# A change to a kernel

A Trainium2 kernel in Tile. Each change is traced through the code before it is run; then its result is given, and at the end why.

## The inputs

From the reference program:

~~~python
kernel_name = 'mk_xattn_seq_d1_seqx_r2_da25b8'
~~~

The reference program's inputs, by name, type and shape:

~~~text
x: float32 [4, 2048, 512]
ctx_1024: float32 [4, 77, 512]
mask_BxSxS2_bk1: bool [4, 2048, 77]
L0_xattn_wq: float32 [512, 512]
L0_xattn_wk: float32 [512, 512]
L0_xattn_wv: float32 [512, 512]
L0_xattn_wo: float32 [512, 512]
L0_xattn_gamma: float32 [512]
L0_xattn_beta: float32 [512]
~~~

## The kernel

This version passes the check below.

~~~python
import contextlib
from contextlib import ExitStack
import concourse.bass as bass
import concourse.tile as tile
from concourse import mybir
from concourse._compat import with_exitstack
F32 = mybir.dt.float32
F32R = mybir.dt.float32r
BF16 = mybir.dt.bfloat16
U8 = mybir.dt.uint8
AF = mybir.ActivationFunctionType
ALU = mybir.AluOpType
AX = mybir.AxisListType
PSUM = bass.MemoryType.PSUM
P = 128
D = 512
H = 16
HD = 32
NK = 77
TAIL_K = 19
NK2 = NK + TAIL_K
NP = H // 2
PW = 160
GH = 4
NG = H // GH
HEADS = [GH * g + j for j in range(GH) for g in range(NG)]
NC_D = D // P
BLK = 256
GRP = 2 * BLK
MASKED = -3.0e38
EPS = 1.0e-5
WARM = 8
NPB = 3
KSCALE = 1.0 / HD**0.5
LATE = 48
CUT = 27
HALVES = [slice(0, D // 2), slice(D // 2, D)]
ORDER = """
S54 T54.3 i31 e54.3 T54.0 O49 q58 e54.0 k47 T54.2 T54.1 +49 t53 S55 T55.0 T55.1 Q59 f47 x50 x52 T55.3 e54.2 T55.2
e54.1 j31 r54 n54 O48 q59 s49 P26.9s +48 S56 e55.0 P26.4s e55.2 e55.1 e55.3 T56.1 T56.0 P26.6g P26.0s V25 T56.2 x51
r55 a25.0 a25.1 t54 e56.1 S57 e56.2 T56.3 T57.2 Q62 P26.2g P26.8s n55 e56.3 T57.1 Q60 t55 u49 b25.0 e56.0 P26.3g Q63
e57.1 p49 e57.2 T57.3 T57.0 r56 w47 s48 b25.1 P26.5s x59 e57.3 x53 S58 P26.10s P26.7g P27.7g q62 e57.0 k46 n56 q60
P27.0s q63 u48 p48 T58.1 T58.2 P26.1s P27.1s P26.11s T58.3 e58.1 r57 t56 P27.11s n57 Q61 P27.6s f46 e58.2 T58.0 V26
q61 a26.1 t57 a26.0 x55 f48 e58.0 S59 P27.2s T59.2 P27.5s e58.3 T59.3 e59.3 P27.3s P28.4g P27.8s T59.0 O51 b26.0
P28.11g T59.1 P27.9s +51 P28.6g r58 e59.2 P28.5g O50 P27.10s b26.1 s51 e59.1 P27.4s n58 S60 Y0 u51 +50 P28.0s x57
e59.0 P28.7g P28.10s V27 T60.0 T60.1 a27.0 T60.2 a27.1 T60.3 e60.1 r59 t58 w46 P28.3s P28.9s S61 n59 O52 P28.1s
e60.3 b27.0 s50 T61.0 T61.3 t59 f49 u50 e61.0 e61.3 T61.2 b27.1 T61.1 O53 P28.8s P29.1g P29.9g e61.2 O54 S62 +52
e61.1 +53 s52 x54 r61 P28.2s V28 +54 P29.7g e60.2 x62 T62.1 T62.2 O55 p50 n61 e60.0 T62.3 x56 P29.4s r60 n60 T62.0
t61 v51 M0 P29.8s a28.0 a28.1 b28.1 b28.0 f50 t60 +55 O57 e62.2 P29.6s e62.1 P29.5s P29.10s +57 P30.6g P29.3s
P29.11s k51 P29.2s P29.0s P30.10s P30.1s e62.0 e62.3 u52 v52 S63 V29 P30.2s T63.0 P30.9s P30.5g s53 P30.7g P30.11a
s55 T63.1 r62 a29.1 P30.4s T63.3 P30.0s e63.0 P30.3s n62 b29.1 T63.2 O56 a29.0 b29.0 e63.1 I54 u53 e63.3 P30.8s s57
h63.0 y55 t62 +56 f51 O59 u55 e63.2 x58 O58 x60 k52 m63.0 y54 V30 h63.1 m63.1 I56 U62.7s U62.6s +59 J56 a30.1 u56
U62.4s U62.8s R63.0 U62.9s x61 U62.11s s59 y57 a30.0 u57 +58 u59 b30.1 b30.0 U62.5s z57 R63.1 y53 J54 R63.3 U62.1s
U62.0a R63.2 w48 E63.0a f52 w51 s58 U62.10s O60 U62.3s +60 w50 O61 U62.2a w52 y58 X63 M1 z53 E63.1a v56 v59 s60 z55
+61 y60 E63.2a u54 W62 u58 k56 E63.3a w49 w57 u60 z54 k59 c62 w54 I61 J61 W63 f56 z58 c63 d62 y61 w53 z60 w55 u61
f59 O62 w56 d63 z61 +62 s62 y62 w58 w61 w59 O63 u62 s63 z62 w60 y63 u63 w62 z63 w63
"""
@with_exitstack
def xattn_layernorm(
    ctx: ExitStack,
    tc: tile.TileContext,
    x: bass.AP,
    xT: bass.AP,
    xT0: bass.AP,
    ctxT: bass.AP,
    mask: bass.AP,
    wq: bass.AP,
    wk: bass.AP,
    wv: bass.AP,
    wo: bass.AP,
    gamma: bass.AP,
    beta: bass.AP,
    out: bass.AP,
):
    nc = tc.nc
    NB = mask.shape[0]
    TPB = mask.shape[2]
    NT = NB * TPB
    NBLK = NT // 2
    ctx.enter_context(tc.manual_schedule())
    const = ctx.enter_context(tc.tile_pool(name="const", bufs=1))
    sb = ctx.enter_context(tc.tile_pool(name="sb", bufs=2))
    ps = ctx.enter_context(tc.tile_pool(name="ps", bufs=8, space=PSUM))
    ring, kept, rows, summed = [], set(), {}, set()
    def bank(name):
        while len(ring) % 8 in kept:
            ring.append(ring[-8])
        ring.append(ring[-8] if kept else ps.tile([P, 512], F32, tag="mm", name=name))
        return ring[-1]
    def keep(k):
        rows[k] = bank(f"row_{k}")
        kept.add((len(ring) - 1) % 8)
        nc.scalar.copy(rows[k], (gam, bet)[k])
    const.tile([P, 96], F32, name="pad")
    wqh = const.tile([P, NC_D, D], F32R, name="wqh")
    wql = const.tile([P, NC_D, D], F32R, name="wql")
    woh = const.tile([P, NC_D, D], F32R, name="woh")
    wol = const.tile([P, NC_D, D], F32R, name="wol")
    kct = const.tile([P, NG, NB, NK2], F32, name="kct")
    vsb = const.tile([NK2, NB, D], F32, name="vsb")
    gam = const.tile([P, D], F32, name="gam")
    bet = const.tile([P, D], F32, name="bet")
    small = const.tile([P, 128], F32, name="small")
    ident = const.tile([P, D // 2], F32, name="ident")
    warm = ident.bitcast(BF16)
    ident = ident[:, :P]
    unit = ident.bitcast(F32R)
    mhalf, mneg, gates = small[:, 0:2], small[:, 2:4], small[:, 4:5]
    last_st = small[:, 8:20].rearrange("p (n s) -> p n s", n=2)
    pbuf = [const.tile([P, NP, PW], F32, name=f"pbuf{i}") for i in range(NPB)]
    vm = small[:NK2, 64:128].rearrange("p (a r) -> p a r", a=2)
    stage_a = sb.tile([P, 2, NC_D, D], F32, tag="PT", name="stage_a")
    stage_b = sb.tile([P, 2, NC_D, D], F32, tag="PT", name="stage_b")
    ctx_f = sb.tile([P, NC_D, NB, NK2], F32, tag="B0", bufs=1, name="ctx_f")
    ctx_h = sb.tile([P, NC_D, NB, P], F32R, tag="B1", bufs=1, name="ctx_h")
    wvh = [sb.tile([P, D], F32R, tag="o", bufs=8, name=f"wvh{c}") for c in range(NC_D)]
    wv2 = [sb.tile([P, 2, D], F32R, tag=t, name=f"wvl{t}") for t in ("AH", "AL")]
    wvl = [wv2[c // 2][:, c % 2] for c in range(NC_D)]
    ctx_2 = [sb.tile([P, 2, NB, P], F32R, tag=t, name=f"ctx_l{t}") for t in ("AH", "AL")]
    ctx_s = [[ctx_h[:, c], ctx_2[c // 2][:, c % 2]] for c in range(NC_D)]
    def wview(w, c):
        return w[c * P : (c + 1) * P, :]
    def split(hi, lo, src):
        nc.scalar.copy(hi, src)
        nc.vector.tensor_tensor(lo, src, hi.bitcast(F32), ALU.subtract)
    def slot(h):
        g, j = divmod(h, GH)
        return 2 * (NG * (j // 2) + g) + j % 2
    def keys_of(h):
        return slice(TAIL_K, NK2) if h % 2 == 0 else slice(0, NK)
    fx, gx, qd, qp, bat, pts = {}, {}, {}, {}, {}, {}
    scs, nmax, sums, bts, at, pas = {}, {}, {}, {}, {}, {}
    od, pos, mvs, rns, vd, ris, ends, flips = {}, {}, {}, {}, {}, {}, {}, {}
    def load_xT(g, c):
        fx[g, c] = sb.tile([P, 2, GRP], F32, tag="xtf", name=f"xtf_{g}_{c}")
        nc.sync.dma_start(fx[g, c], xT[g, :, c : c + 2])
    def cast_xT(g, c):
        if g not in gx:
            gx[g] = [sb.tile([P, NC_D, GRP], F32R, tag=t, name=f"{t}_{g}") for t in ("xth", "xtl")]
        nc.scalar.copy(gx[g][0][:, c : c + 2], fx[g, c])
    def split_xT(g, c):
        h, l = (a[:, c : c + 2] for a in gx[g])
        nc.gpsimd.tensor_tensor(l, fx.pop((g, c)), h.bitcast(F32), ALU.subtract)
    def q_rows(pq, m, g, rs):
        h, l = gx[g]
        n = 0
        for c in range(NC_D):
            for w, r in ((wqh, h), (wqh, l), (wql, h)):
                nc.tensor.matmul(pq, w[:, c, m * P : (m + 1) * P], r[:, c, rs], start=(n == 0), stop=(n == 11))
                n += 1
    def q_visit(g, m):
        if g not in qd:
            qd[g] = sb.tile([P, NG, GRP], F32, tag="q", name=f"q_{g}")
        pq = qp[g, m] = bank(f"pq_{g}_{m}")
        if g:
            q_rows(pq, m, g, slice(0, GRP))
        else:
            for i in range(2):
                q_rows(pq[:, i * BLK : (i + 1) * BLK], m + i, 0, slice(BLK, GRP))
    def q_evac(g, m):
        pq = qp.pop((g, m))
        if g:
            nc.vector.tensor_copy(qd[g][:, m, :], pq)
        else:
            nc.vector.tensor_copy(qd[0][:, m : m + 2, BLK:], pq.rearrange("p (m r) -> p m r", m=2))
    def keys_part(pks, m, cs):
        for c in cs:
            n = 0
            for w, i in ((woh, 0), (woh, 1), (wol, 0)):
                nc.tensor.matmul(
                    pks[m][:, : NB * (NK + 1)],
                    w[:, c, m * P : (m + 1) * P],
                    ctx_s[c][i][:, :, : NK + 1],
                    start=(c == 0 and n == 0),
                    stop=(c == NC_D - 1 and n == 2),
                )
                n += 1
    def keys_evac(pks, m):
        for i, eng in ((m, nc.scalar), (m + 1, nc.vector)):
            pk = pks[i][:, : NB * (NK + 1)].rearrange("p (b k) -> p b k", b=NB)[:, :, :NK]
            for dst, src in ((kct[:, i, :, TAIL_K:], pk), (kct[:, i, :, :TAIL_K], pk[:, :, NK - TAIL_K :])):
                if eng is nc.scalar:
                    eng.activation(dst, src, AF.Copy, scale=KSCALE)
                else:
                    eng.tensor_scalar(dst, src, KSCALE, None, ALU.mult)
    def value_rows():
        vi = sb.tile([NK2, 2, 32], F32, tag="o", bufs=8, name="vi")
        for q0 in range(0, NK2, 32):
            for a, (z0, z1) in enumerate(((NK, NK2), (NK - TAIL_K, NK))):
                nc.vector.memset(vi[q0 : q0 + 32, a], 1.0)
                lo, hi = max(z0, q0), min(z1, q0 + 32)
                if lo < hi:
                    nc.vector.memset(vi[q0 : q0 + 32, a, lo - q0 : hi - q0], 0.0)
        nc.vector.transpose(vm, vi)
    def deal_last():
        for a in (ctx_h, *ctx_2):
            dealt = a[:, :, NB - 1, :NK2].rearrange("p c (r k) -> p c r k", k=32)
            nc.scalar.copy(a[:, :, : NB - 1, NK2:], dealt.bitcast(F32))
    def values(r):
        pv = bank(f"pv_{r}")
        n = 0
        for c in range(NC_D):
            for i, v in ((0, wvh), (0, wvl), (1, wvh)):
                nc.tensor.matmul(pv, ctx_s[c][i][:, r, :], v[c], start=(n == 0), stop=(n == 11))
                n += 1
        vd[r] = pv
    def values_evac(r):
        pv = vd.pop(r)
        for b, p0, k0, n in ((r, 0, 0, NK2), (NB - 1, NK2, 32 * r, 32)):
            src, dst = (a.rearrange("p (q a d) -> p q a d", a=2, d=HD) for a in (pv[p0 : p0 + n], vsb[k0 : k0 + n, b]))
            rows_of = vm[k0 : k0 + n, :, 0][:, None, :, None].to_broadcast((n, NP, 2, HD))
            nc.vector.tensor_tensor(dst, src, rows_of, ALU.mult)
    def load_wv():
        for c in range(NC_D):
            nc.sync.dma_start(stage_b[:, 0, c], wview(wv, c))
            nc.gpsimd.dma_start(wvh[c], wview(wv, c))
    def gate(src):
        nc.gpsimd.tensor_copy(gates, src)
    def split_wv():
        for c in range(NC_D):
            nc.vector.tensor_tensor(wvl[c], stage_b[:, 0, c], wvh[c].bitcast(F32), ALU.subtract)
    def load_wo():
        for c in range(NC_D):
            nc.sync.dma_start(stage_b[:, 1, c], wview(wo, c))
        nc.gpsimd.dma_start(woh, wo.rearrange("(c p) e -> p c e", p=P))
        nc.sync.dma_start(gam, gamma.to_broadcast((P, D)))
        nc.sync.dma_start(bet, beta.to_broadcast((P, D)))
    def split_wo(c):
        nc.gpsimd.tensor_tensor(wol[:, c], stage_b[:, 1, c], woh[:, c].bitcast(F32), ALU.subtract)
    def load_mask(b):
        m8 = sb.tile([P, TPB, NK], U8, tag="m8", bufs=1, name=f"m8_{b}")
        nc.sync.dma_start(m8, mask[b])
        mb = sb.tile([P, TPB, NK2], BF16, tag="mb", name=f"mb_{b}")
        nz = sb.tile([P, TPB], F32, tag="nz", name=f"nz_{b}")
        bat[b] = (mb, nz, m8)
    def mask_bias(b, ts=slice(0, TPB)):
        mb, nz, m8 = bat[b]
        nc.vector.tensor_scalar(mb[:, ts, TAIL_K:], m8[:, ts], MASKED, None, ALU.mult)
        nc.vector.tensor_scalar(mb[:, ts, :TAIL_K], m8[:, ts, NK - TAIL_K :], MASKED, None, ALU.mult)
    def mask_min(b):
        mb, nz, m8 = bat[b]
        nc.vector.tensor_reduce(nz, m8, AX.X, ALU.min)
    def mask_nan(b):
        nz = bat[b][1]
        nc.vector.tensor_scalar(nz, nz, 3.0e38, 10.0, ALU.mult, ALU.mult)
        nc.vector.tensor_scalar(nz, nz, 0.0, EPS, ALU.mult, ALU.add)
    def scores(t):
        qs = qd[t // 4]
        nmax[t] = sb.tile([P, H], F32, tag="nm", bufs=3, name=f"nm_{t}")
        sums[t] = sb.tile([P, H], F32, tag="sum", bufs=3, name=f"sum_{t}")
        sc = scs[t] = [bank(f"sc_{t}_{j}") for j in range(GH)]
        for g in range(NG):
            for half in range(0, P, P // 2):
                for j in range(GH):
                    q = slice(HD * j, HD * (j + 1))
                    r0 = (t % 4) * P + half
                    nc.tensor.matmul(
                        sc[j][half : half + P // 2, g * NK : (g + 1) * NK],
                        qs[q, g, r0 : r0 + P // 2],
                        kct[q, g, t // TPB, keys_of(j)],
                        start=True,
                        stop=True,
                    )
    def maxima(t, lo, hi):
        pb = pbuf[t % NPB]
        mb = bat[t // TPB][0]
        nm = nmax[t]
        for h in HEADS[lo:hi]:
            g, j = divmod(h, GH)
            i = slot(h)
            nc.vector.tensor_tensor_reduce(
                pb[:, i // 2, (i % 2) * NK : (i % 2 + 1) * NK],
                scs[t][j][:, g * NK : (g + 1) * NK],
                mb[:, t % TPB, keys_of(h)],
                -1.0,
                3.0e38,
                ALU.add,
                ALU.min,
                accum_out=nm[:, i : i + 1],
            )
    def exps(t, lo, hi):
        pb = pbuf[t % NPB]
        for i in map(slot, HEADS[lo:hi]):
            p = pb[:, i // 2, (i % 2) * NK : (i % 2 + 1) * NK]
            nc.scalar.activation(
                p, p, AF.Exp, bias=nmax[t][:, i : i + 1], scale=-1.0, accum_out=sums[t][:, i : i + 1]
            )
    def recip(t):
        ris[t] = sb.tile([P, H], F32, tag="ri", bufs=3, name=f"ri_{t}")
        nc.vector.reciprocal(ris[t], sums[t])
    def normalise(t):
        pv = pbuf[t % NPB][:, :, : 2 * NK].rearrange("p q (a k) -> p q a k", a=2)
        rv = ris[t].rearrange("p (q a) -> p q a", a=2)[:, :, :, None]
        nc.gpsimd.tensor_tensor(pv, pv, rv.to_broadcast((P, NP, 2, NK)), ALU.mult)
    def half_view(ap, r):
        return ap[:, r * H // 2 : (r + 1) * H // 2]
    def recip_half(t, r):
        if t not in ris:
            ris[t] = sb.tile([P, H], F32, tag="ri", bufs=3, name=f"ri_{t}")
        nc.vector.reciprocal(half_view(ris[t], r), half_view(sums[t], r))
    def normalise_half(t, r):
        pv = pbuf[t % NPB][:, r * NG : (r + 1) * NG, : 2 * NK].rearrange("p q (a k) -> p q a k", a=2)
        rv = half_view(ris[t], r).rearrange("p (q a) -> p q a", a=2)[:, :, :, None]
        nc.gpsimd.tensor_tensor(pv, pv, rv.to_broadcast((P, NG, 2, NK)), ALU.mult)
    def transp(t):
        b, tt = divmod(t, 2)
        if b not in bts:
            bts[b] = sb.tile([P, 5, 2 * NP * 32], F32, tag=f"B{b % 2}", bufs=1, name=f"B_{b}")
        if b < NBLK - 1:
            bt = bts[b].rearrange("p c (q t r) -> p c q t r", q=NP, t=2)[:, :, :, tt, :]
        else:
            bt = bts[b].rearrange("p c (t q r) -> p c q t r", q=NP, t=2)[:, :, :, tt, :]
        nc.vector.transpose(
            bt.rearrange("p c q r -> p q c r"),
            pbuf[t % NPB].rearrange("p q (c r) -> p q c r", c=5),
        )
    def regroup_part(b, n, queue, cols=slice(0, 2 * NP * 32)):
        if b not in pts:
            pts[b] = sb.tile([P, 4, 2, 2 * NP * 32], F32, tag="PT", name=f"PT_{b}")
        c, i = divmod(n, 4)
        bt = bts[b][32 * i : 32 * i + 32, :, cols]
        src = bt[:, 2:3].to_broadcast((32, 2, cols.stop - cols.start)) if c == 2 else bt[:, c : c + 4 : 3]
        queue.dma_start(pts[b][32 * c : 32 * c + 32, i, :, cols], src)
    def regroup(b):
        for n in range(12):
            regroup_part(b, n, nc.sync)
    def regroup_tile(t, n, queue):
        tt = t % 2
        regroup_part(t // 2, n, queue, slice(tt * NP * 32, (tt + 1) * NP * 32))
    def flip(t, i):
        pr = flips[t, i] = bank(f"pr_{t}_{i}")
        for k in range(GH):
            q, a = divmod(GH * i + k, 2)
            nc.tensor.transpose(pr[:NK, k * P : (k + 1) * P], pbuf[t % NPB][:, q, a * NK : (a + 1) * NK], ident)
    def flipped(t):
        b, tt = divmod(t, 2)
        if b not in pts:
            pts[b] = sb.tile([P, 4, 2, 2 * NP * 32], F32, tag="PT", name=f"PT_{b}")
        return pts[b].rearrange("p i a (t x r) -> p (i a) t x r", t=2, r=P)[:NK, :, tt]
    def flip_evac(t, i, copy):
        rows_of = flips[t, i][:NK].rearrange("p (q a r) -> p q a r", q=2, a=2)
        copy(flipped(t)[:, 2 * i : 2 * i + 2], rows_of)
    def av(b):
        pt = pts[b].rearrange("p i a (q t r) -> p i a q t r", q=NP, t=2)
        for i in range(2):
            pas[b, i] = bank(f"pa_{b}_{i}")
        for g in range(NG):
            for j in range(GH):
                h = g * GH + j
                nc.tensor.matmul(
                    pas[b, g // 2][HD * j : HD * (j + 1), (g % 2) * BLK : (g % 2 + 1) * BLK],
                    vsb[:, 2 * b // TPB, HD * h : HD * (h + 1)],
                    pt[:NK2, :, h % 2, slot(h) // 2].rearrange("p i t r -> p t i r"),
                    start=True,
                    stop=True,
                )
    def av_flipped(t):
        b, tt = divmod(t, 2)
        pas[b, tt] = bank(f"pa_{b}_{tt}")
        turned = spare(NG - 1)[:NK]
        for g in range(NG):
            for j in range(GH):
                h = g * GH + j
                nc.tensor.matmul(
                    pas[b, tt][HD * j : HD * (j + 1), g * P : (g + 1) * P],
                    (turned if h % 2 else vsb[:NK, NB - 1])[:, HD * h : HD * (h + 1)],
                    flipped(t)[:, slot(h) // 2, slot(h) % 2],
                    start=True,
                    stop=True,
                )
    def av_tile(t):
        if (t, 0) in flips:
            av_flipped(t)
            return
        b, tt = divmod(t, 2)
        pt = pts[b].rearrange("p i a (t q r) -> p i a t q r", q=NP, t=2)
        pas[b, tt] = bank(f"pa_{b}_{tt}")
        for g in range(NG):
            for j in range(GH):
                h = g * GH + j
                nc.tensor.matmul(
                    pas[b, tt][HD * j : HD * (j + 1), g * P : (g + 1) * P],
                    vsb[:, t // TPB, HD * h : HD * (h + 1)],
                    pt[:NK2, :, h % 2, tt, slot(h) // 2],
                    start=True,
                    stop=True,
                )
    def at_part(b, k, i, by_tile):
        if by_tile:
            return at[b][k][:, :, i * P : (i + 1) * P], pas[b, i].rearrange("p (m r) -> p m r", m=NG)
        return at[b][k][:, 2 * i : 2 * i + 2], pas[b, i].rearrange("p (m r) -> p m r", m=2)
    def av_hi(b, i, by_tile=False):
        if b not in at:
            at[b] = [sb.tile([P, NG, BLK], F32R, tag=t, name=f"{t}_{b}") for t in ("AH", "AL")]
        nc.scalar.copy(*at_part(b, 0, i, by_tile))
    def av_lo(b, i, by_tile=False):
        hv, pv = at_part(b, 0, i, by_tile)
        nc.vector.tensor_tensor(at_part(b, 1, i, by_tile)[0], pv, hv.bitcast(F32), ALU.subtract)
    def place(t):
        if t < NT - 8:
            od[t] = sb.tile([P, D], F32, tag="o", bufs=8, name=f"o_{t}")
        elif t < NT - 4:
            if 0 not in ends:
                ends[0] = sb.tile([P, NC_D, GRP], F32R, tag="xth", name="o_end").bitcast(F32)
            od[t] = ends[0][:, t % 4]
        else:
            if t // 2 not in ends:
                ends[t // 2] = sb.tile([P, 2, GRP], F32, tag="xtf", name=f"o_end_{t}")
            od[t] = ends[t // 2][:, t % 2]
    def load_x(t):
        place(t)
        nc.sync.dma_start(od[t], x[t * P : (t + 1) * P, :])
    def resid(t):
        pos[t] = bank(f"po_{t}")
        if t < NT - 4:
            nc.tensor.matmul(pos[t], ident, od[t], start=True, stop=False)
            return
        place(t)
        for c in range(NC_D):
            for n, part in enumerate(gx[t // 4]):
                rows_t = part[:, c, t % 4 * P : (t % 4 + 1) * P]
                nc.tensor.matmul(pos[t][:, c * P : (c + 1) * P], rows_t, unit, start=(c == 0 and n == 0), stop=False)
    def o_proj(t):
        b, tt = divmod(t, 2)
        rs = slice(tt * P, tt * P + P)
        ah, al = at[b]
        first = t not in pos
        if first:
            pos[t] = bank(f"po_{t}")
        prods = [(n == 2, c, a, w) for c in range(NC_D) for n, (a, w) in enumerate(((ah, woh), (ah, wol), (al, woh)))]
        if t >= 2 * CUT:
            prods.sort(key=lambda p: p[0])
        halves = [slice(0, D)] if t < NT - 1 else HALVES
        for cols in halves:
            for n, (_, c, a, w) in enumerate(prods):
                go = first and n == 0 and cols.start == 0
                done = n == 11 and cols.stop == D
                nc.tensor.matmul(pos[t][:, cols], a[:, c, rs], w[:, c, cols], start=go, stop=done)
    def residual(t):
        nc.vector.tensor_tensor(od[t], pos.pop(t), od[t], ALU.add)
    def moments(t):
        b, tt = divmod(t, 2)
        st = sb.tile([P, 6], F32, tag="st", bufs=3, name=f"st_{t}")
        nc.vector.bn_stats(st, od[t])
        if tt == 0:
            mvs[b] = sb.tile([P, 2, 2], F32, tag="mv", bufs=3, name=f"mv_{b}")
            rns[b] = sb.tile([P, 2, 2], F32, tag="rn", bufs=3, name=f"rn_{b}")
        mv, rn = mvs[b], rns[b]
        nc.vector.bn_aggr(mv[:, tt, :], st)
        nz = bat[t // TPB][1]
        if tt == 1:
            k = (t - 1) % TPB
            nc.gpsimd.tensor_tensor(rn[:, 0, :], mv[:, :, 1], nz[:, k : k + 2], ALU.add)
            nc.gpsimd.tensor_tensor(rn[:, 0, :], rn[:, 0, :], mhalf, ALU.pow)
            nc.gpsimd.tensor_tensor(rn[:, 1, :], mv[:, :, 0], rn[:, 0, :], ALU.mult)
            nc.gpsimd.tensor_tensor(rn[:, 1, :], rn[:, 1, :], mneg, ALU.mult)
    def scale(t):
        o = od[t]
        tt = t % 2
        rn = rns[t // 2]
        nc.scalar.activation(o, o, AF.Identity, bias=rn[:, 1, tt : tt + 1], scale=rn[:, 0, tt : tt + 1])
    def affine(t):
        o = od[t]
        nc.gpsimd.tensor_tensor(o, o, gam, ALU.mult)
        nc.gpsimd.tensor_tensor(o, o, bet, ALU.add)
    def store(t):
        nc.sync.dma_start(out[t * P : (t + 1) * P, :], od.pop(t))
    def moments_one(t):
        if t < NT - 1:
            st = sb.tile([P, 6], F32, tag="st", bufs=3, name=f"st_{t}")
            nc.vector.bn_stats(st, pos.get(t, od[t]))
        else:
            st = last_st
            for n, cols in enumerate(HALVES):
                nc.vector.bn_stats(st[:, n], pos.get(t, od[t])[:, cols])
        mvs[t, 1] = sb.tile([P, 4], F32, tag="mvt", bufs=64 - LATE, name=f"mvt_{t}")
        nc.vector.bn_aggr(mvs[t, 1][:, :2], st)
    def spare(i):
        if "spare" not in ends:
            ends["spare"] = sb.tile([P, NG, GRP], F32, tag="q", name="spare")
        return ends["spare"][:, i]
    def turn_values():
        v = spare(NG - 1)
        nc.sync.dma_start(v[:TAIL_K], vsb[NK:, NB - 1])
        nc.sync.dma_start(v[TAIL_K:NK], vsb[: NK - TAIL_K, NB - 1])
    def act_mean(t):
        mvs[t, 1] = sb.tile([P, 4], F32, tag="mvt", bufs=64 - LATE, name=f"mvt_{t}")
        nc.scalar.activation(
            spare(t % (NG - 1)), pos.get(t, od[t]), AF.Identity, scale=1.0 / D, accum_out=mvs[t, 1][:, 0:1]
        )
    def act_squares(t):
        mv = mvs[t, 1]
        nc.scalar.activation(
            spare(t % (NG - 1)), pos.get(t, od[t]), AF.Square, bias=mv[:, 0:1], scale=-1.0, accum_out=mv[:, 1:2]
        )
        summed.add(t)
    def rsqrt_one(t):
        mv = mvs[t, 1]
        k = t % TPB
        eps = bat[t // TPB][1][:, k : k + 1]
        if t in summed:
            nc.gpsimd.tensor_scalar(mv[:, 2:3], mv[:, 1:2], 1.0 / D, eps, ALU.mult, ALU.add)
        else:
            nc.gpsimd.tensor_tensor(mv[:, 2:3], mv[:, 1:2], eps, ALU.add)
        nc.gpsimd.tensor_tensor(mv[:, 2:3], mv[:, 2:3], mhalf[:, :1], ALU.pow)
    def bias_one(t):
        mv = mvs[t, 1]
        nc.gpsimd.tensor_tensor(mv[:, 3:4], mv[:, 0:1], mv[:, 2:3], ALU.mult)
        nc.gpsimd.tensor_tensor(mv[:, 3:4], mv[:, 3:4], mneg[:, :1], ALU.mult)
    def scale_one(t):
        mv = mvs[t, 1]
        nc.scalar.activation(od[t], pos.pop(t, od[t]), AF.Identity, bias=mv[:, 3:4], scale=mv[:, 2:3])
    def pool_scale(t):
        mv = mvs[t, 1]
        nc.gpsimd.tensor_scalar(od[t], od[t], mv[:, 0:1], mv[:, 2:3], ALU.subtract, ALU.mult)
    def stretch(t):
        nc.scalar.activation(od[t], od[t], AF.Identity, scale=mvs[t, 1][:, 2:3])
    def shift(t):
        nc.gpsimd.tensor_tensor(od[t], od[t], bet, ALU.add)
    def centre(t):
        row = gam if t in pos else rows.get(0, gam)
        nc.vector.scalar_tensor_tensor(od[t], pos.pop(t, od[t]), mvs[t, 1][:, 0:1], row, ALU.subtract, ALU.mult)
    def finish_last(t):
        for cols, queue in zip(HALVES, (nc.sync, nc.scalar)):
            o = od[t][:, cols]
            nc.vector.scalar_tensor_tensor(o, o, mvs[t, 1][:, 2:3], rows.get(1, bet)[:, cols], ALU.mult, ALU.add)
            queue.dma_start(out[t * P : (t + 1) * P, cols], o)
    def finish(t):
        nc.vector.scalar_tensor_tensor(od[t], od[t], mvs[t, 1][:, 2:3], rows.get(1, bet), ALU.mult, ALU.add)
    nc.gpsimd.memset(ident[:, : P // 2], 0.0)
    nc.gpsimd.memset(mhalf, -0.5)
    nc.gpsimd.memset(mneg, -1.0)
    for pb in pbuf:
        nc.gpsimd.memset(pb[:, :, 2 * NK :], 0.0)
    pw = bank("pw")
    for i in range(WARM):
        nc.tensor.matmul(pw, warm[:, :P], warm[:, None, :P].to_broadcast((P, 4, P)), start=True, stop=True)
    for c in range(0, NC_D, 2):
        fx[0, c] = sb.tile([P, 2, GRP], F32, tag="xtf", name=f"xtf_0_{c}")
    gx[0] = [sb.tile([P, NC_D, GRP], F32R, tag=t, name=f"{t}_0") for t in ("xth", "xtl")]
    qd[0] = sb.tile([P, NG, GRP], F32, tag="q", name="q_0")
    x0h, x0l = (a[:, :, :BLK] for a in gx[0])
    f0 = {c: fx[0, c].rearrange("p c r -> p (c r)").rearrange("p (h c r) -> p h c r", h=2, c=2) for c in (0, 2)}
    for c in range(0, NC_D, 2):
        nc.sync.dma_start(f0[c][:, 0], xT0[0, :, c : c + 2])
        (nc.sync if c else nc.scalar).dma_start(stage_a[:, 0, c], wview(wq, c))
        nc.sync.dma_start(stage_a[:, 0, c + 1], wview(wq, c + 1))
    for c in range(NC_D):
        if c % 2 == 0:
            nc.sync.dma_start(ctx_f[:, c : c + 2], ctxT[:, c : c + 2])
        nc.sync.dma_start(stage_a[:, 1, c], wview(wk, c))
    load_mask(0)
    for c in range(0, NC_D, 2):
        nc.sync.dma_start(f0[c][:, 1], xT0[1, :, c : c + 2])
    value_rows()
    pq0 = [bank(f"pq_0_{m}") for m in range(NG)]
    for c in range(NC_D):
        if c == 0:
            nc.vector.tensor_copy(wqh[:, 0], stage_a[:, 0, 0])
        split(x0h[:, c], x0l[:, c], f0[c // 2 * 2][:, 0, c % 2])
        if c == 0:
            nc.vector.tensor_tensor(wql[:, 0], stage_a[:, 0, 0], wqh[:, 0].bitcast(F32), ALU.subtract)
        else:
            split(wqh[:, c], wql[:, c], stage_a[:, 0, c])
        for n, (w, r) in enumerate(((wqh, x0h), (wqh, x0l), (wql, x0h))):
            for m in range(NG):
                nc.tensor.matmul(
                    pq0[m][:, :BLK],
                    w[:, c, m * P : (m + 1) * P],
                    r[:, c, :],
                    start=(c == 0 and n == 0),
                    stop=(c == NC_D - 1 and n == 2),
                )
    for c in range(NC_D):
        split(ctx_s[c][0][:, :, :NK2], ctx_s[c][1][:, :, :NK2], ctx_f[:, c])
        split(woh[:, c], wol[:, c], stage_a[:, 1, c])
    for m in range(0, NG, 2):
        nc.scalar.copy(qd[0][:, m, :BLK], pq0[m][:, :BLK])
        nc.vector.tensor_copy(qd[0][:, m + 1, :BLK], pq0[m + 1][:, :BLK])
    pks = [bank(f"pk_{m}") for m in range(NG)]
    for c in range(NC_D):
        for m in range(NG):
            keys_part(pks, m, (c,))
    for c in range(0, NC_D, 2):
        split(*(a[:, c : c + 2, BLK:] for a in gx[0]), f0[c][:, 1])
    deal_last()
    q_visit(0, 0)
    mask_bias(0, slice(0, TPB // 2))
    gate(stage_a[:, 1, NC_D - 1, D - 1 :])
    load_wv()
    for m in range(0, NG, 2):
        keys_evac(pks, m)
    mask_min(0)
    for c in range(0, NC_D, 2):
        fx[1, c] = stage_a[:, 0, c : c + 2]
        nc.sync.dma_start(fx[1, c], xT[1, :, c : c + 2])
    for c in range(0, NC_D, 2):
        load_xT(2, c)
    NGRP = NT // 4
    early = {0: [(0, 2)], 1: [(1, 0), (1, 1)], 2: [(1, 2), (1, 3)], 3: [], 4: [(2, 0), (2, 1)]}
    casts = {0: [(1, 0), (1, 2)], 2: [(2, 0), (2, 2)]}
    def visits(u):
        return early[u] if u in early else [divmod(u + 5, 4)] * (u + 5 < 4 * NGRP)
    def pieces(u):
        return casts.get(u) or [((u + 8) // 4, u % 4)] * (u + 8 < 4 * NGRP)
    evac = [(0, 0)]
    for u in range(0, 2 * CUT, 2):
        n = u // 2
        m, k = divmod(u, TPB)
        for q in pieces(u + 2):
            if u >= 4:
                load_xT(*q)
        for t in (u - 4, u - 3):
            if t >= 0:
                load_x(t)
        scores(u)
        maxima(u, 0, H // 2)
        if u == 2:
            recip(1)
            normalise(1)
            split_wo(0)
            split_wo(1)
        for q in evac:
            q_evac(*q)
        maxima(u, H // 2, H)
        for q in pieces(u):
            cast_xT(*q)
        exps(u, 0, H)
        for q in pieces(u):
            split_xT(*q)
        if u == 0:
            mask_bias(0, slice(TPB // 2, TPB))
        if u >= 6:
            o_proj(u - 6)
        for v in {2: (0,)}.get(u, ()):
            values(v)
        for q in visits(u):
            q_visit(*q)
        if u >= 6:
            residual(u - 6)
            moments(u - 6)
        if u == 2:
            load_xT(*pieces(4)[0])
        if u == 2:
            transp(0)
        if u:
            transp(u - 1)
            regroup(n - 1)
        if u == 2:
            values_evac(0)
        if u == 4:
            values_evac(2)
        if u >= 8:
            scale(u - 8)
            scale(u - 7)
        if u >= 8:
            affine(u - 8)
        if u != 2:
            for q in visits(u):
                q_evac(*q)
        if u == 0:
            load_wo()
            nc.gpsimd.memset(ident, 0.0)
            nc.gpsimd.affine_select(unit, unit, [[-1, P]], ALU.not_equal, 1.0, base=0, channel_multiplier=1)
        if k == TPB - 6 and m + 1 < NB:
            load_mask(m + 1)
        if k == TPB - 4 and m + 1 < NB:
            mask_bias(m + 1)
        if k == TPB - 2 and m + 1 < NB:
            mask_min(m + 1)
            mask_nan(m + 1)
        if u:
            recip(u)
        if u >= 4:
            av(n - 2)
            av_hi(n - 2, 0)
            av_hi(n - 2, 1)
        scores(u + 1)
        maxima(u + 1, 0, H // 4)
        if u >= 4:
            av_lo(n - 2, 0)
        maxima(u + 1, H // 4, H // 2)
        if u >= 4:
            av_lo(n - 2, 1)
        maxima(u + 1, H // 2, H)
        if u == 0:
            mask_nan(0)
            split_wv()
            recip(0)
        if u == 2:
            for q in visits(u):
                q_evac(*q)
        normalise(u)
        for c in {2: (2, 3)}.get(u, ()):
            split_wo(c)
        if u >= 8:
            affine(u - 7)
        exps(u + 1, 0, H // 4)
        exps(u + 1, H // 4, H)
        if u >= 5:
            o_proj(u - 5)
        if u >= 5:
            residual(u - 5)
        if u >= 4:
            transp(u)
        if u == 2:
            values(1)
            values_evac(1)
            values(2)
        evac = visits(u + 1)
        for q in evac:
            q_visit(*q)
        if u >= 5:
            moments(u - 5)
        if u:
            recip(u + 1)
            normalise(u + 1)
        if u == 2:
            transp(2)
        if u >= 8:
            store(u - 8)
            store(u - 7)
    tile_ops = {
        "S": scores, "r": recip, "n": normalise, "t": transp, "W": av_tile, "x": load_x, "X": resid, "O": o_proj,
        "+": residual, "u": rsqrt_one, "y": centre, "z": finish, "k": scale, "f": affine, "w": store,
        "v": bias_one, "K": stretch, "G": shift, "p": pool_scale, "I": act_mean, "J": act_squares, "M": keep,
    }
    tile_parts = {"T": maxima, "e": exps}
    visits = {"Q": q_visit, "q": q_evac}
    inputs = {"g": load_xT, "i": cast_xT, "j": split_xT}
    q4, by = H // 4, {"s": nc.sync, "a": nc.scalar, "g": nc.gpsimd}
    def do(op, k, part=0, queue="s"):
        if op == "k" and k >= LATE:
            scale_one(k)
        elif op == "z" and k == NT - 1:
            finish_last(k)
        elif op == "w" and k == NT - 1:
            od.pop(k)
        elif op in tile_ops:
            tile_ops[op](k)
        elif op in tile_parts:
            tile_parts[op](k, q4 * part, q4 * part + q4)
        elif op == "s":
            (moments_one if k >= LATE else moments)(k)
        elif op in "hm":
            (recip_half if op == "h" else normalise_half)(k, part)
        elif op in visits:
            visits[op](*divmod(k, 4))
        elif op in inputs:
            inputs[op](k // 2, k % 2 * 2)
        elif op == "P":
            regroup_part(k, part, by[queue])
        elif op == "U":
            regroup_tile(k, part, by[queue])
        elif op == "R":
            flip(k, part)
        elif op == "E":
            flip_evac(k, part, nc.vector.tensor_copy if queue == "v" else nc.scalar.copy)
        elif op == "Y":
            turn_values()
        elif op == "V":
            av(k)
        elif op in "ab":
            (av_hi if op == "a" else av_lo)(k, part)
        else:
            (av_hi if op == "c" else av_lo)(k // 2, k % 2, True)
    for word in ORDER.split():
        op, (k, part) = word[0], (word[1:] + ".").split(".")[:2]
        queue = part[-1:] if part[-1:].isalpha() else ""
        do(op, int(k), int(part[: len(part) - len(queue)] or 0), queue or "s")
def kernel(
    x,
    ctx_1024,
    mask_BxSxS2_bk1,
    L0_xattn_wq,
    L0_xattn_wk,
    L0_xattn_wv,
    L0_xattn_wo,
    L0_xattn_gamma,
    L0_xattn_beta,
):
    import numpy as np
    import concourse.bacc as bacc
    from concourse.bass_utils import run_bass_kernel_spmd
    x = np.asarray(x)
    c = np.asarray(ctx_1024)
    mk = np.asarray(mask_BxSxS2_bk1)
    B, S, Dm = x.shape
    NKc = c.shape[1]
    N = B * S
    xf = np.ascontiguousarray(x.reshape(N, Dm))
    arrays = {
        "x": xf,
        "xT": np.ascontiguousarray(xf.reshape(N // GRP, GRP, Dm // P, P).transpose(0, 3, 2, 1)),
        "xT0": np.ascontiguousarray(xf[:GRP].reshape(2, BLK, Dm // P, P).transpose(0, 3, 2, 1)),
        "ctxT": np.ascontiguousarray(
            np.concatenate([c, c[:, NK - TAIL_K :]], 1).reshape(B, NK2, Dm // P, P).transpose(3, 2, 0, 1)
        ),
        "mask": np.ascontiguousarray(mk.reshape(B, S // P, P, NKc).transpose(0, 2, 1, 3)),
        "wq": np.ascontiguousarray(L0_xattn_wq),
        "wk": np.ascontiguousarray(L0_xattn_wk),
        "wv": np.ascontiguousarray(L0_xattn_wv),
        "wo": np.ascontiguousarray(L0_xattn_wo),
        "gamma": np.ascontiguousarray(L0_xattn_gamma).reshape(1, Dm),
        "beta": np.ascontiguousarray(L0_xattn_beta).reshape(1, Dm),
    }
    nc = bacc.Bacc("TRN2", target_bir_lowering=False, num_devices=1, dynamic_dma_scratch_size=8192)
    args = [
        nc.dram_tensor(n, a.shape, mybir.dt.from_np(a.dtype), kind="ExternalInput").ap() for n, a in arrays.items()
    ]
    o = nc.dram_tensor("out", (N, Dm), F32, kind="ExternalOutput").ap()
    with tile.TileContext(nc, schedule_with_timeline_sim=True) as tc:
        xattn_layernorm(tc, *args, o)
    r = run_bass_kernel_spmd(nc, [arrays], core_ids=[0])
    return r.results[0]["out"].reshape(B, S, Dm)
~~~

## The check

Each version is built for the chip and then run in the instruction-level simulator with its race detector on. The run must end, and the outputs must be finite and agree with the reference within bounds. A version can fail by a data race, a semaphore race, a deadlock, NaN or inf, wrong values, a read of memory that it has not written, or a refusal by the build. The simulator fills memory that was never written with NaN and refuses most reads of bytes that still belong to an earlier tile. Tile gives a tile its slot at its first write; tiles of one tag take their slots in the order in which the code first writes them, while other ready work may be reordered; a deadlock over slots is found when the kernel is built. The race detector takes semaphore waits and drains, with what follows from them, as order. Queue order serves between TensorE's matmuls and transposes, except in the row-tile case below; on another engine it does not order a compute instruction's write after an earlier compute instruction's read, whatever the distance. It also counts as data races, when nothing orders them, two engines on one PSUM bank and 32-partition quadrant, reads included; two matmuls from different row tiles of one tiling mode into one bank and quadrant; and two Pool instructions in which different Q7 cores both read or both write the same 16 partitions, the cores being counted from each operand's start partition. A wait on an engine's compute instruction covers its earlier compute instructions. Most reads of SBUF or PSUM bytes last written under another tensor's name are refused, padding included.

## Change 1, to the kernel above

~~~diff
--- before.py
+++ after.py
@@ -28,13 +28,20 @@
 BLK = 256
 GRP = 2 * BLK
 MASKED = -3.0e38
+CEIL = 2.9e38
 EPS = 1.0e-5
 WARM = 8
 NPB = 3
 KSCALE = 1.0 / HD**0.5
 LATE = 48
 CUT = 27
+JOIN = 6
 HALVES = [slice(0, D // 2), slice(D // 2, D)]
+PAIR = """
+S x-4 x-3 g5 a-3.1 q4 b-3.0 T0.1 b-3.1 T0.3 T0.0 T0.2 k-8 k-7 e0.1 e0.3 e0.0 e0.2 L B O-6 O-5 T1.0 T1.1 T1.2 +-6 T1.3
+i4 j4 e1.0 e1.1 e1.2 e1.3 t-1 f-8 w-8 r0 n0 f-7 w-7 P-1 +-5 s-6 s-5 Q5 Q6 t0 q5 r1 n1 V-2 a-2.0
+"""
+JOINT = """ a24.1 b24.0 b24.1 """
 ORDER = """
 S54 T54.3 i31 e54.3 T54.0 O49 q58 e54.0 k47 T54.2 T54.1 +49 t53 S55 T55.0 T55.1 Q59 f47 x50 x52 T55.3 e54.2 T55.2
 e54.1 j31 r54 n54 O48 q59 s49 P26.9s +48 S56 e55.0 P26.4s e55.2 e55.1 e55.3 T56.1 T56.0 P26.6g P26.0s V25 T56.2 x51
@@ -105,7 +112,7 @@
     warm = ident.bitcast(BF16)
     ident = ident[:, :P]
     unit = ident.bitcast(F32R)
-    mhalf, mneg, gates = small[:, 0:2], small[:, 2:4], small[:, 4:5]
+    mhalf, mneg, gates, meps = small[:, 0:2], small[:, 2:4], small[:, 4:5], small[:, 5:6]
     last_st = small[:, 8:20].rearrange("p (n s) -> p n s", n=2)
     pbuf = [const.tile([P, NP, PW], F32, name=f"pbuf{i}") for i in range(NPB)]
     vm = small[:NK2, 64:128].rearrange("p (a r) -> p a r", a=2)
@@ -137,7 +144,8 @@
     def cast_xT(g, c):
         if g not in gx:
             gx[g] = [sb.tile([P, NC_D, GRP], F32R, tag=t, name=f"{t}_{g}") for t in ("xth", "xtl")]
-        nc.scalar.copy(gx[g][0][:, c : c + 2], fx[g, c])
+        eng = nc.scalar.copy if g < 4 else nc.gpsimd.tensor_copy
+        eng(gx[g][0][:, c : c + 2], fx[g, c])
     def split_xT(g, c):
         h, l = (a[:, c : c + 2] for a in gx[g])
         nc.gpsimd.tensor_tensor(l, fx.pop((g, c)), h.bitcast(F32), ALU.subtract)
@@ -228,39 +236,50 @@
     def split_wo(c):
         nc.gpsimd.tensor_tensor(wol[:, c], stage_b[:, 1, c], woh[:, c].bitcast(F32), ALU.subtract)
     def load_mask(b):
-        m8 = sb.tile([P, TPB, NK], U8, tag="m8", bufs=1, name=f"m8_{b}")
+        m8 = sb.tile([P, TPB, NK2], U8, tag="m8", bufs=1, name=f"m8_{b}")
         nc.sync.dma_start(m8, mask[b])
         mb = sb.tile([P, TPB, NK2], BF16, tag="mb", name=f"mb_{b}")
-        nz = sb.tile([P, TPB], F32, tag="nz", name=f"nz_{b}")
-        bat[b] = (mb, nz, m8)
+        bat[b] = (mb, m8)
     def mask_bias(b, ts=slice(0, TPB)):
-        mb, nz, m8 = bat[b]
-        nc.vector.tensor_scalar(mb[:, ts, TAIL_K:], m8[:, ts], MASKED, None, ALU.mult)
-        nc.vector.tensor_scalar(mb[:, ts, :TAIL_K], m8[:, ts, NK - TAIL_K :], MASKED, None, ALU.mult)
-    def mask_min(b):
-        mb, nz, m8 = bat[b]
-        nc.vector.tensor_reduce(nz, m8, AX.X, ALU.min)
-    def mask_nan(b):
-        nz = bat[b][1]
-        nc.vector.tensor_scalar(nz, nz, 3.0e38, 10.0, ALU.mult, ALU.mult)
-        nc.vector.tensor_scalar(nz, nz, 0.0, EPS, ALU.mult, ALU.add)
+        mb, m8 = bat[b]
+        nc.vector.tensor_scalar(mb[:, ts], m8[:, ts], MASKED, None, ALU.mult)
     def scores(t):
-        qs = qd[t // 4]
         nmax[t] = sb.tile([P, H], F32, tag="nm", bufs=3, name=f"nm_{t}")
         sums[t] = sb.tile([P, H], F32, tag="sum", bufs=3, name=f"sum_{t}")
-        sc = scs[t] = [bank(f"sc_{t}_{j}") for j in range(GH)]
+        sc = [bank(f"sc_{t}_{j}") for j in range(GH)]
+        scs[t] = {(g, j): sc[j][:, g * NK : (g + 1) * NK] for g in range(NG) for j in range(GH)}
         for g in range(NG):
             for half in range(0, P, P // 2):
                 for j in range(GH):
-                    q = slice(HD * j, HD * (j + 1))
-                    r0 = (t % 4) * P + half
-                    nc.tensor.matmul(
-                        sc[j][half : half + P // 2, g * NK : (g + 1) * NK],
-                        qs[q, g, r0 : r0 + P // 2],
-                        kct[q, g, t // TPB, keys_of(j)],
-                        start=True,
-                        stop=True,
-                    )
+                    score(t, g, j, half)
+    def score(t, g, j, half):
+        q = slice(HD * j, HD * (j + 1))
+        r0 = (t % 4) * P + half
+        nc.tensor.matmul(
+            scs[t][g, j][half : half + P // 2],
+            qd[t // 4][q, g, r0 : r0 + P // 2],
+            kct[q, g, t // TPB, keys_of(j)],
+            start=True,
+            stop=True,
+        )
+    def scores_pair(b):
+        for t in (2 * b, 2 * b + 1):
+            nmax[t] = sb.tile([P, H], F32, tag="nm", bufs=3, name=f"nm_{t}")
+            sums[t] = sb.tile([P, H], F32, tag="sum", bufs=3, name=f"sum_{t}")
+            scs[t] = {}
+        own = [bank(f"sc_{b}_{j}") for j in range(GH)]
+        both = [bank(f"sc_{b}_{j}") for j in ("e", "f")]
+        units = []
+        for j in range(GH):
+            mine = [(2 * b, g) for g in range(NG)] + [(2 * b + 1, g) for g in range(NG)]
+            for i, (t, g) in enumerate(mine):
+                bk, at = (own[j], i) if i < 6 else (both[j // 2], 2 * (j % 2) + i - 6)
+                scs[t][g, j] = bk[:, at * NK : (at + 1) * NK]
+            units.append(mine[6:] + mine[:6] if j % 2 == 0 else mine)
+        for i in range(2 * NG):
+            for half in range(0, P, P // 2):
+                for j in range(GH):
+                    score(*units[j][i], j, half)
     def maxima(t, lo, hi):
         pb = pbuf[t % NPB]
         mb = bat[t // TPB][0]
@@ -270,10 +289,10 @@
             i = slot(h)
             nc.vector.tensor_tensor_reduce(
                 pb[:, i // 2, (i % 2) * NK : (i % 2 + 1) * NK],
-                scs[t][j][:, g * NK : (g + 1) * NK],
+                scs[t][g, j],
                 mb[:, t % TPB, keys_of(h)],
                 -1.0,
-                3.0e38,
+                CEIL,
                 ALU.add,
                 ALU.min,
                 accum_out=nm[:, i : i + 1],
@@ -447,10 +466,8 @@
             rns[b] = sb.tile([P, 2, 2], F32, tag="rn", bufs=3, name=f"rn_{b}")
         mv, rn = mvs[b], rns[b]
         nc.vector.bn_aggr(mv[:, tt, :], st)
-        nz = bat[t // TPB][1]
         if tt == 1:
-            k = (t - 1) % TPB
-            nc.gpsimd.tensor_tensor(rn[:, 0, :], mv[:, :, 1], nz[:, k : k + 2], ALU.add)
+            nc.vector.tensor_scalar(rn[:, 0, :], mv[:, :, 1], EPS, None, ALU.add)
             nc.gpsimd.tensor_tensor(rn[:, 0, :], rn[:, 0, :], mhalf, ALU.pow)
             nc.gpsimd.tensor_tensor(rn[:, 1, :], mv[:, :, 0], rn[:, 0, :], ALU.mult)
             nc.gpsimd.tensor_tensor(rn[:, 1, :], rn[:, 1, :], mneg, ALU.mult)
@@ -496,12 +513,10 @@
         summed.add(t)
     def rsqrt_one(t):
         mv = mvs[t, 1]
-        k = t % TPB
-        eps = bat[t // TPB][1][:, k : k + 1]
         if t in summed:
-            nc.gpsimd.tensor_scalar(mv[:, 2:3], mv[:, 1:2], 1.0 / D, eps, ALU.mult, ALU.add)
+            nc.gpsimd.tensor_scalar(mv[:, 2:3], mv[:, 1:2], 1.0 / D, meps, ALU.mult, ALU.add)
         else:
-            nc.gpsimd.tensor_tensor(mv[:, 2:3], mv[:, 1:2], eps, ALU.add)
+            nc.gpsimd.tensor_tensor(mv[:, 2:3], mv[:, 1:2], meps, ALU.add)
         nc.gpsimd.tensor_tensor(mv[:, 2:3], mv[:, 2:3], mhalf[:, :1], ALU.pow)
     def bias_one(t):
         mv = mvs[t, 1]
@@ -530,6 +545,7 @@
     nc.gpsimd.memset(ident[:, : P // 2], 0.0)
     nc.gpsimd.memset(mhalf, -0.5)
     nc.gpsimd.memset(mneg, -1.0)
+    nc.gpsimd.memset(meps, EPS)
     for pb in pbuf:
         nc.gpsimd.memset(pb[:, :, 2 * NK :], 0.0)
     pw = bank("pw")
@@ -590,7 +606,6 @@
     load_wv()
     for m in range(0, NG, 2):
         keys_evac(pks, m)
-    mask_min(0)
     for c in range(0, NC_D, 2):
         fx[1, c] = stage_a[:, 0, c : c + 2]
         nc.sync.dma_start(fx[1, c], xT[1, :, c : c + 2])
@@ -604,7 +619,7 @@
     def pieces(u):
         return casts.get(u) or [((u + 8) // 4, u % 4)] * (u + 8 < 4 * NGRP)
     evac = [(0, 0)]
-    for u in range(0, 2 * CUT, 2):
+    for u in range(0, JOIN, 2):
         n = u // 2
         m, k = divmod(u, TPB)
         for q in pieces(u + 2):
@@ -666,9 +681,6 @@
             load_mask(m + 1)
         if k == TPB - 4 and m + 1 < NB:
             mask_bias(m + 1)
-        if k == TPB - 2 and m + 1 < NB:
-            mask_min(m + 1)
-            mask_nan(m + 1)
         if u:
             recip(u)
         if u >= 4:
@@ -684,7 +696,6 @@
             av_lo(n - 2, 1)
         maxima(u + 1, H // 2, H)
         if u == 0:
-            mask_nan(0)
             split_wv()
             recip(0)
         if u == 2:
@@ -723,7 +734,7 @@
     tile_ops = {
         "S": scores, "r": recip, "n": normalise, "t": transp, "W": av_tile, "x": load_x, "X": resid, "O": o_proj,
         "+": residual, "u": rsqrt_one, "y": centre, "z": finish, "k": scale, "f": affine, "w": store,
-        "v": bias_one, "K": stretch, "G": shift, "p": pool_scale, "I": act_mean, "J": act_squares, "M": keep,
+        "v": bias_one, "L": load_mask, "B": mask_bias, "K": stretch, "G": shift, "p": pool_scale, "I": act_mean, "J": act_squares, "M": keep,
     }
     tile_parts = {"T": maxima, "e": exps}
     visits = {"Q": q_visit, "q": q_evac}
@@ -764,10 +775,36 @@
             (av_hi if op == "a" else av_lo)(k, part)
         else:
             (av_hi if op == "c" else av_lo)(k // 2, k % 2, True)
-    for word in ORDER.split():
+    def read(word):
         op, (k, part) = word[0], (word[1:] + ".").split(".")[:2]
         queue = part[-1:] if part[-1:].isalpha() else ""
-        do(op, int(k), int(part[: len(part) - len(queue)] or 0), queue or "s")
+        return op, int(k or 0), int(part[: len(part) - len(queue)] or 0), queue or "s"
+    def pair(n):
+        u = 2 * n
+        for word in PAIR.split():
+            op, k, part, queue = read(word)
+            if op == "S":
+                scores_pair(n)
+            elif op in "LB":
+                m, at = divmod(u, TPB)
+                if at == TPB - (6 if op == "L" else 4) and m + 1 < NB:
+                    do(op, m + 1)
+            elif op == "P" and "." not in word:
+                regroup(n + k)
+            elif op in "Qq":
+                if op == "Q" or divmod(2 * n + k, 4) in qp:
+                    do(op, 2 * n + k)
+            elif op in "gij":
+                do(op, n + k)
+            elif op in "PVab":
+                if op in "PV" or n + k > JOIN // 2 - 3:
+                    do(op, n + k, part, queue)
+            elif u + k >= 0:
+                do(op, u + k, part, queue)
+    for n in range(JOIN // 2, CUT):
+        pair(n)
+    for word in (JOINT + ORDER).split():
+        do(*read(word))
 def kernel(
     x,
     ctx_1024,
@@ -786,7 +823,6 @@
     c = np.asarray(ctx_1024)
     mk = np.asarray(mask_BxSxS2_bk1)
     B, S, Dm = x.shape
-    NKc = c.shape[1]
     N = B * S
     xf = np.ascontiguousarray(x.reshape(N, Dm))
     arrays = {
@@ -796,7 +832,9 @@
         "ctxT": np.ascontiguousarray(
             np.concatenate([c, c[:, NK - TAIL_K :]], 1).reshape(B, NK2, Dm // P, P).transpose(3, 2, 0, 1)
         ),
-        "mask": np.ascontiguousarray(mk.reshape(B, S // P, P, NKc).transpose(0, 2, 1, 3)),
+        "mask": np.ascontiguousarray(
+            np.concatenate([mk[..., NK - TAIL_K :], mk], -1).reshape(B, S // P, P, NK2).transpose(0, 2, 1, 3)
+        ),
         "wq": np.ascontiguousarray(L0_xattn_wq),
         "wk": np.ascontiguousarray(L0_xattn_wk),
         "wv": np.ascontiguousarray(L0_xattn_wv),
~~~

### Trace

1. Hunks in order.
- Constants: `CEIL`, `JOIN = 6`, the `PAIR` and `JOINT` order strings.
- `meps = small[:, 5:6]`, a new view of `small`.
- `cast_xT`: the copy into tag `xth` moves to GpSimd for g >= 4.
- Mask: `m8` widens to NK2, `nz` goes, and so do `mask_min` and `mask_nan`; one `tensor_scalar` fills `mb`.
- `scores` splits into `score`. The new `scores_pair` takes 6 PSUM banks for two tiles.
- `maxima` reads `scs[t][g, j]` and seeds with `CEIL`.
- `moments` adds `EPS` on VectorE; `rsqrt_one` reads `meps`; a memset writes `meps`.
- The old loop stops at u = 4. `pair(n)` runs n = 3..26, then `JOINT + ORDER`.
- Host: the mask becomes tail plus keys, width 96.

2. Bank layout in `scores_pair`. For each j, `mine` has 8 entries: (2b, g0..3), then (2b+1, g0..3). Entries 0..5 go to `own[j]` at columns up to 6·77 = 462 <= 512. Entries 6 and 7 go to `both[j // 2]` at `2 * (j % 2) + i - 6`: positions 0, 1 for even j, and 2, 3 for odd j, ending at column 308. Columns are disjoint and in range. So j = 0 and j = 1 share bank `e`, and j = 2 and j = 3 share bank `f`.

3. Which row tile does each j use? `score` reads `qd[t // 4][q, ...]` and `kct[q, ...]` with `q = slice(HD * j, HD * (j + 1))`. The operands start at partition 32j with K = 32. The Trainium skill, page "TensorE: Matmul & The Clock Gate", states that the row position of a tile follows the start partition of its operands. The four j are therefore four row tiles. The output is `[half : half + 64]` for every j, so all of them have the same tile shape and the same quadrant pairs, 0-1 or 2-3. In the old `scores` each j owned bank `sc[j]`, so no bank saw two row tiles.

4. Do two row tiles write one bank and quadrant? Issue order for b = 3, with `units[j] = mine[6:] + mine[:6]` for even j:
- i = 0, 1: j = 0 writes bank `e`, partitions 0-63 and then 64-127; j = 2 writes `f`; j = 1 and j = 3 write their own banks.
- i = 2..5: every j writes its own bank.
- i = 6, 7: j = 1 writes `e` and j = 3 writes `f`, on the same partition halves.

Row tile 0 and row tile 32 both write bank `e`, quadrants 0-3. The rotation puts four trips, 32 matmuls, between them. That is queue distance only.

5. Is there a wait between them? All 64 matmuls are emitted back to back by the triple loop, with no other instruction among them. The check accepts queue order between TensorE instructions except across row tiles, and it counts two matmuls from different row tiles of one tiling mode into one bank and quadrant as a race. The Trainium skill, page "PSUM — Partial Sum Buffer", states that different row tiles cannot access one bank at the same time, that software must synchronise them, and that disjoint columns do not help. Tile gives two TensorE instructions on one tensor queue order only.

Could a wait arise indirectly? The waits in this run are of two kinds. The first write of each bank waits for the readers of that slot's earlier tile. The matmuls also wait for the evacuation of `qd`. All of these were traced before `scores_pair`, so none follows from the i = 0, 1 writes into `e`. The first readers of `e` are `T1.2` and `T1.3` (heads with j = 2, 3 read `f`; `T1.0` and `T1.1` read `e`), all traced after the whole loop. No line orders the j = 1 writes after the j = 0 writes. This is a PSUM data race, present from `pair(3)` and in every later pair.

6. Bookkeeping at the join, which could stop the build first.
- The old loop ends with `q_visit(2, 2)` at u = 5. At u = 4 `av(0)`, `av_hi(0, ·)` and `av_lo(0, ·)` are complete.
- In `pair(3)`, `q4` gives divmod(10, 4) = (2, 2), which is in `qp` and is evacuated.
- `a-3.1` and `b-3.*` have n + k = 0, which is not > 0, so they are skipped.
- `g5` is `load_xT(4, 0)`. The old u = 4 loaded `pieces(6)` = (3, 2), which `i4` and `j4` (index 7) consume.
- `x-4`, `x-3` load tiles 2 and 3; tiles 0 and 1 were loaded at u = 4.
- `O-6`, `O-5` are tiles 0 and 1, with `at[0]` present. `k`, `f` and `w` at -8 and -7 are negative and skipped.
- `t-1` = 5 follows `normalise(5)`; `P-1` regroups block 2; `V-2` is `av(1)` with `pts[1]` present.

No key is missing on the first trip.

7. Middle and last trips.
- `Q5` and `q5` pair inside a trip. `Q6` is evacuated by the next trip's `q4`, because 2n + 6 = 2(n + 1) + 4.
- n = 26: `g31` is (15, 2); `i30` and `j30` are (15, 0); `Q57`, `q57`, `Q58`; `V24`, `a24.0`; `s46`, `s47`; `w44`, `w45`; `x48`, `x49`; `t51`, `t52`; `P25`.
- `JOINT` supplies `a24.1 b24.0 b24.1`. `ORDER` continues with `i31`, `q58`, `k47`, `k46`, `w46`, `t53`, `V25`, `O48`, `x50`.

The seam is consistent.

8. PSUM ring of 8. Each pair takes 6 + 2 (`O`) + 2 (`Q`) + 2 (`V`) = 12 banks.
- `S` is followed by `O-6` and `O-5` at positions 7 and 8.
- `Q5` reuses the slot of `own[0]`, whose `T` readers are already traced.
- The previous `Q6`, `pa0` and `pa1` sit three, two and one places before `S`, so `S` takes the slots at offsets -8..-3 from its start.
- Offset -3 is the previous `Q6`, and `both[1]` reuses it. Its evacuation `q4` is traced after `S`, on VectorE.

Does that close a cycle? VectorE work ahead of `q4` is the previous pair's, ending in `t0`, `q5` and `r1`. None of it depends on this `S`, and `b-3.0` comes after `q4`. `q4` can run, the slot frees, and the j = 2 matmul proceeds. The `O` banks reuse `pa0` and `pa1`, which are read by `a-3.1` and `b-3.*` earlier. No deadlock follows from these lines. That wait falls at i = 0, before any j = 1 write to `e`, and does not repair step 5.

9. Remaining places.
- `meps` is written by its memset under `small` before any `u` word.
- The host mask layout equals the old `mb`: tail in columns 0..18, keys in 19..95.
- `m8` grows by TPB·19 bytes per partition and `nz` is freed, so growth is small.
- A fully masked row gives a minimum of 2.9e38, exp(-3e38 + 2.9e38) = 0, a sum of 0 and a reciprocal of inf, hence NaN, as the old `nz` produced. An unmasked row is unchanged.
- The GpSimd copy has SBUF operands from partition 0 on both sides. It writes F32R, as `split_xT` does on that engine; whether a copy rounds alike the Trainium skill does not say.
- `moments` now hands `rn[:, 0, :]` from VectorE to GpSimd, an ordinary cross-engine dependency on one tile.

10. Weighing. The cross-row-tile writes into banks `e` and `f` (steps 4 and 5) occur on every schedule, first in `pair(3)`, and no printed line orders them. A slot deadlock was tested in step 8 and not found. Doubts about the GpSimd copy's rounding are only possible and would show later, in the values. The forecast is a data race in PSUM within `scores_pair`.

Verdict before the run: it fails with a data race (chance of passing: 22 in 100).

### Result

The version failed with a data race.

~~~text
PsumBankConflict: PSUM bank conflict (core 0): PE WRITE(sc_3_e_1056) and the earlier PE WRITE(sc_3_e_1056) both use PSUM bank 4, partitions 0-31, and nothing orders them: the earlier instruction is PE instruction #497 and engine PE is only synchronized with PE instructions through #475. PSUM collision: two Tensor Engine matmuls from different row tiles (stationary operands at SBUF partitions 0 and 32, tiling mode 32x64) write the same PSUM bank quadrant (partitions 0-63 and 0-63) without ordering. The PE array runs different row tiles of one tiling mode concurrently; on trn2 this is NRT error 1004 (PSUM_COLLISION) at 4 or more fp32 columns per matmul and silently wrong sums at 1-2 columns.
Prior Instruction I-1066 :  PE Matmult out=[dt.float32@sc_3_e_1056_set+77:[[512, 64], [1, 77]]] in=[dt.float32@kct_71_set+1171:[[1536, 32], [1, 77]], dt.float32@q_1_529_set+1920:[[2048, 32], [1, 64]]] start_tensor_calc=True stop_tensor_calc=True tile_size=(32, 64) tile_position=(0, 0) 
Current Instruction I-1107 :  PE Matmult out=[dt.float32@sc_3_e_1056_set+154:[[512, 64], [1, 77]]] in=[dt.float32@kct_71_set+49920:[[1536, 32], [1, 77]], dt.float32@q_1_529_set+66944:[[2048, 32], [1, 64]]] start_tensor_calc=True stop_tensor_calc=True tile_size=(32, 64) tile_position=(32, 0) 
~~~

## Trying a fix

Steps 4 and 5 found this fault: `sc_3_e_1056` is bank `e` of `pair(3)`; I-1066 is j = 0 (row tile 0), I-1107 is j = 1 (row tile 32), and PE is synchronized only through #475, before #497. Bank `f` has the same slip. A real wait is needed.

~~~diff
--- before.py
+++ after.py
@@ -39,5 +39,5 @@
 HALVES = [slice(0, D // 2), slice(D // 2, D)]
 PAIR = """
-S x-4 x-3 g5 a-3.1 q4 b-3.0 T0.1 b-3.1 T0.3 T0.0 T0.2 k-8 k-7 e0.1 e0.3 e0.0 e0.2 L B O-6 O-5 T1.0 T1.1 T1.2 +-6 T1.3
+S x-4 x-3 g5 a-3.1 q4 b-3.0 T0.1 b-3.1 T0.3 T0.0 T0.2 k-8 k-7 e0.1 e0.3 e0.0 e0.2 L B O-6 O-5 T1.0 T1.2 D T1.1 +-6 T1.3
 i4 j4 e1.0 e1.1 e1.2 e1.3 t-1 f-8 w-8 r0 n0 f-7 w-7 P-1 +-5 s-6 s-5 Q5 Q6 t0 q5 r1 n1 V-2 a-2.0
 """
@@ -274,11 +274,17 @@
             mine = [(2 * b, g) for g in range(NG)] + [(2 * b + 1, g) for g in range(NG)]
             for i, (t, g) in enumerate(mine):
-                bk, at = (own[j], i) if i < 6 else (both[j // 2], 2 * (j % 2) + i - 6)
+                bk, at = (own[j], i) if i < 6 else (both[j // 2], i - 6)
                 scs[t][g, j] = bk[:, at * NK : (at + 1) * NK]
-            units.append(mine[6:] + mine[:6] if j % 2 == 0 else mine)
+            units.append(mine[6:] + mine[:6] if j % 2 == 0 else mine[:6])
         for i in range(2 * NG):
             for half in range(0, P, P // 2):
                 for j in range(GH):
-                    score(*units[j][i], j, half)
+                    if i < len(units[j]):
+                        score(*units[j][i], j, half)
+    def scores_rest(b):
+        for g in (2, 3):
+            for half in range(0, P, P // 2):
+                for j in (1, 3):
+                    score(2 * b + 1, g, j, half)
     def maxima(t, lo, hi):
         pb = pbuf[t % NPB]
@@ -786,4 +792,6 @@
             if op == "S":
                 scores_pair(n)
+            elif op == "D":
+                scores_rest(n)
             elif op in "LB":
                 m, at = divmod(u, TPB)
~~~

The eight odd-j matmuls into `e` and `f` now follow `T1.0` and `T1.2` and overwrite the columns those read, so each must wait for VectorE reads that themselves waited for the even-j writes. Six banks remain. `T1.1` and `T1.3` come after, and `T1.0` and `T1.2` need none of the delayed matmuls, so no cycle shows. Later faults the race hid, such as the GpSimd cast's rounding, are the main risk. Chance of passing: 73 in 100.

The patched version passed the check.

The run confirms that the even-j writes into `e` and `f` are now ordered before the odd-j writes; the patched version was not run on a chip. It cures the fault: `D` waits for real reads in `T1.0` and `T1.2`. Given up are the unbroken issue of 64 matmuls, since TensorE waits on VectorE before the last eight, and the separate columns for odd j. No run tested the column reuse alone.

## Why change 1 failed

The deciding rule is the one that step 5 cites: matmuls from different row tiles of one tiling mode need software synchronisation on one bank and quadrant. In the passing kernel each j had its own bank, `sc[j]`.

On a chip, overlapping 77-column writes raise error 1004. Whether writes 40 matmuls apart overlap was not run.

The trace in hindsight. Steps 4 and 5 decided it, with the right bank, row tiles and rule.

Step 5, "The first readers of `e` are `T1.2` and `T1.3`", is false: those read `f`, and `T1.0` and `T1.1` read `e`, as its own parenthesis says. Step 5, "All of these were traced before `scores_pair`", is false from `pair(4)` on: `q4`, reader of the slot that the sixth bank of `S` reuses, is traced after `S`.

Step 8 is false where it says that `both[1]` reuses that slot and that the wait "falls at i = 0"; its claim that `Q5` reuses the slot of `own[0]` rests on the same order of the calls, which does not set the slots. Slots go by first write, in the order `both[0]`, `own[1]`, `both[1]`, `own[3]`, `own[0]`, `own[2]`. So the sixth bank is `own[2]`, first written at i = 2. The wait on `q4` still does not follow from any write into `e`.

Step 4, "32 matmuls, between them", counts whole trips only; the reported pair has 40 between.

The patched version keeps the GpSimd copy, `CEIL` and the six-bank allocation and passes, which closes the doubt of step 8 at the build and the doubt of step 9 in the simulator only.

To carry over. When a change packs matmul outputs into fewer PSUM banks, list the operand start partition and tile shape of every writer of each bank and quadrant. Writers from different row tiles of one tiling mode must be ordered by semaphore waits or drains, or by what follows from them; disjoint columns and queue distance do not count as order in the check.
